# A change to a kernel

A Trainium2 kernel in raw Bass. Each change is traced through the code before it is run; then its result is given, and at the end why.

## The inputs

From the reference program:

~~~python
kernel_name = 'mk_seq_postln_d1_jaxref_r4_2e080e'
_drawn_inputs = setup_inputs
def setup_inputs(seed: int=0):
    np.random.seed(seed)
    _w = jnp.asarray
    def _L0_attn_setup():
        import jax, jax.numpy as jnp
        import numpy as np
        D_MODEL = 512
        N_HEADS = 16
        HEAD_DIM = D_MODEL // N_HEADS
        LN_EPS = 1e-06
        NEG_INF = float('-inf')
        def _layernorm_scale_only(x, scale):
            mean = jnp.mean(x, axis=-1, keepdims=True)
            var = jnp.var(x, axis=-1, keepdims=True)
            return (x - mean) * jax.lax.rsqrt(var + LN_EPS) * scale
        key = jax.random.key(seed)
        ks = jax.random.split(key, 4)
        B, S = (2, 512)
        x = jax.random.normal(ks[0], (B, S, D_MODEL), dtype=jnp.float32)
        Wqkv = jax.random.normal(ks[1], (D_MODEL, 3 * D_MODEL), dtype=jnp.float32) * 0.02
        q_ln_scale = jnp.ones((D_MODEL,), dtype=jnp.float32)
        k_ln_scale = jnp.ones((D_MODEL,), dtype=jnp.float32)
        out_W = jax.random.normal(ks[2], (D_MODEL, D_MODEL), dtype=jnp.float32) * 0.02
        return {'x': x, 'Wqkv': Wqkv, 'q_ln_scale': q_ln_scale, 'k_ln_scale': k_ln_scale, 'out_W': out_W}
    _L0_attn_in = _L0_attn_setup()
    def _L0_ffn_setup():
        import jax, jax.numpy as jnp
        import numpy as np
        ZERO_POINT = 128.0
        def _dequant(wq, scale):
            return (wq.astype(jnp.float32) - ZERO_POINT) * scale[:, None]
        key = jax.random.key(seed)
        ks = jax.random.split(key, 7)
        H, I = (512, 2048)
        B, S = (2, 512)
        hidden_state = jax.random.normal(ks[0], (B, S, H), dtype=jnp.float32)
        gate_w = jax.random.randint(ks[1], (I, H), 0, 64, dtype=jnp.int32)
        up_w = jax.random.randint(ks[2], (I, H), 0, 64, dtype=jnp.int32)
        down_w = jax.random.randint(ks[3], (H, I), 0, 64, dtype=jnp.int32)
        gate_scale = jax.random.uniform(ks[4], (I,), dtype=jnp.float32) * 0.02
        up_scale = jax.random.uniform(ks[5], (I,), dtype=jnp.float32) * 0.02
        down_scale = jax.random.uniform(ks[6], (H,), dtype=jnp.float32) * 0.02
        return {'hidden_state': hidden_state, 'gate_w': gate_w, 'gate_scale': gate_scale, 'up_w': up_w, 'up_scale': up_scale, 'down_w': down_w, 'down_scale': down_scale}
    _L0_ffn_in = _L0_ffn_setup()
    _d = {'L0_attn_x': _L0_attn_in['x'], 'L0_attn_Wqkv': _L0_attn_in['Wqkv'], 'L0_attn_q_ln_scale': _L0_attn_in['q_ln_scale'], 'L0_attn_k_ln_scale': _L0_attn_in['k_ln_scale'], 'L0_attn_out_W': _L0_attn_in['out_W'], 'L0_ffn_gate_w': _L0_ffn_in['gate_w'], 'L0_ffn_gate_scale': _L0_ffn_in['gate_scale'], 'L0_ffn_up_w': _L0_ffn_in['up_w'], 'L0_ffn_up_scale': _L0_ffn_in['up_scale'], 'L0_ffn_down_w': _L0_ffn_in['down_w'], 'L0_ffn_down_scale': _L0_ffn_in['down_scale']}
    _x0 = _d['L0_attn_x']
    _d['L0_attn_x'] = jax.random.normal(jax.random.fold_in(jax.random.key(seed), 1), (1, 4096, 512), dtype=_x0.dtype)
    del _x0
    return _d
def setup_inputs(seed=0):
    import zlib
    import numpy as np
    out = dict(_drawn_inputs(seed))
    spreads = {'L0_attn_q_ln_scale': (1.0, 0.6), 'L0_attn_k_ln_scale': (1.0, 0.6)}
    factors = {}
    for name, (base, spread) in spreads.items():
        noise = np.random.default_rng([zlib.crc32(name.encode()), seed]).standard_normal(out[name].shape)
        drawn = base * np.exp(spread * noise) if base else spread * noise
        out[name] = jnp.asarray(drawn.astype(out[name].dtype))
    for name, factor in factors.items():
        out[name] = (out[name] * factor).astype(out[name].dtype)
    return out
~~~

## The kernel

This version passes the check below. Parts that the changes do not touch are left out, as marked.

~~~python
from contextlib import ExitStack
import concourse.bass as bass
from concourse import mybir
F32 = mybir.dt.float32
F32R = mybir.dt.float32r
BF16 = mybir.dt.bfloat16
I32 = mybir.dt.int32
ALU = mybir.AluOpType
ACT = mybir.ActivationFunctionType
AX = mybir.AxisListType
P = 128
KIB = 1024
S = 4096
D = 512
HEADS = 16
HD = D // HEADS
INNER = 2048
CH = 512
NCH = S // CH
ST = CH // P
DC = D // P
HG = P // HD
NG = HEADS // HG
# ... lines 24 to 30 left out
ROWS = 3 * HD + 2
# ... lines 32 to 38 left out
def key_load(sp, dr, keep, g, j, s):
    for r, src in enumerate(("k_hi", "k_lo", "k_hi")):
        sp.dma_start(keep["keys"][r * HD:(r + 1) * HD, j, :, :].bitcast(F32),
                     dr[src].rearrange("(g h r) s -> g r h s", h=HG, r=HD)[bass.ds(g, 1), :, :, j * CH:(j + 1) * CH]
                     .rearrange("g r h s -> (g r) h s")).then_inc(s, 16)
def one_load(sp, dr, keep, j, s):
    sp.dma_start(keep["keys"][3 * HD:ROWS, j, :, :].bitcast(F32), dr["one_rows"].rearrange("a (h s) -> a h s", h=HG)).then_inc(s, 16)
def query_load(sp, dr, keep, g, ch, b, s):
    for r, src in enumerate(("q_hi", "q_hi", "q_lo")):
        sp.dma_start(keep["queries"][r * HD:(r + 1) * HD, b, :, :].bitcast(F32),
                     dr[src].rearrange("(g h r) s -> g r h s", h=HG, r=HD)[bass.ds(g, 1), :, :, ch * CH:(ch + 1) * CH]
                     .rearrange("g r h s -> (g r) h s")).then_inc(s, 16)
    sp.dma_start(keep["queries"][3 * HD:ROWS, b, :, :].bitcast(F32),
                 dr["shift"].rearrange("a (g h) s -> a g h s", h=HG)[:, bass.ds(g, 1), :, ch * CH:(ch + 1) * CH]
# ... lines 53 to 56 left out
HALF = 2
# ... lines 58 to 60 left out
def ctx_load(sp, dr, keep, n, h):
    sp.dma_start(keep["cp_lo"][:, h, :, :].bitcast(F32),
                 dr["ctx"].rearrange("(g r) s -> r g s", r=P)[:, :, bass.ds(n * CH + h * HC, HC)]).then_inc(keep["ctx_in"][h], 16)
def x_load(sp, io, keep, n, h):
    sp.dma_start(keep["x_res"][:, h, :, :], io["x"].rearrange("(m t p) d -> m p t d", t=HALF, p=P)[bass.ds(n * 2 + h, 1)]
                 .rearrange("m p t d -> (m p) t d")).then_inc(keep["x_res_in"][h], 16)
def inv_load(sp, dr, keep, n):
    for h in range(HG):
        sp.dma_start(keep["y_raw"][h * HD:(h + 1) * HD, :, :],
                     dr["inverse"].rearrange("n (g h) s -> n h g s", h=HG)[bass.ds(n, 1), h, :, :]
                     .to_broadcast([HD, NG, CH])).then_inc(keep["inv_ready"], 16)
def weight_load(sp, dr, keep, to, j):
    sp.dma_start(to.bitcast(F32), dr["wq"].rearrange("(b t) p d -> b p t d", t=ST)[j]).then_inc(keep["weights_in"][j], 16)
def store_chunk(sp, dr, keep, g, ch):
    sp.wait_ge(keep["sums_taken"], NCH * g + ch + 2)
    sp.nop(nofuse=True)
    sp.dma_start(dr["sums"].rearrange("n (g h) s -> n g h s", h=HG)[ch, bass.ds(g, 1), :, :]
                 .rearrange("g h s -> (g h) s"), keep["sums_out"][0:P:HD, ch % 2, :]).then_inc(keep["ctx_stored"][ch % 2], 16)
    sp.wait_ge(keep["ctx_taken"], NCH * g + ch + 2)
    sp.nop(nofuse=True)
    sp.dma_start(dr["ctx"].rearrange("(g r) s -> g r s", r=P)[bass.ds(g, 1), :, ch * CH:(ch + 1) * CH]
                 .rearrange("g r s -> (g r) s"), keep["ctx_out"][:, ch % 2, :]).then_inc(keep["ctx_stored"][ch % 2], 16)
def context(dve, keep, n, h):
    k = HALF * n + h
    cp_hi, cp_lo = keep["cp_hi"], keep["cp_lo"]
    dve.wait_ge(keep["ctx_in"][h], 16 * n + 16)
    if h == 0:
        dve.wait_ge(keep["inv_ready"], 16 * HG * n + 16 * HG)
    scaled = keep["y_raw"][:, :, h * HC:(h + 1) * HC]
    dve.tensor_tensor(scaled, cp_lo[:, h, :, :].bitcast(F32), scaled, ALU.mult).then_inc(keep["c_scaled"], 1)
    dve.wait_ge(keep["c_scaled"], k + 1)
    dve.tensor_copy(cp_hi[:, h, :, :], scaled).then_inc(keep["c_high"], 1)
    dve.wait_ge(keep["c_high"], k + 1)
    dve.tensor_tensor(cp_lo[:, h, :, :], scaled, cp_hi[:, h, :, :].bitcast(F32), ALU.subtract).then_inc(keep["c_ready"], 1)
def project(nc, io, dr, keep):
    ACCS = 4
    NU, NJ = 3 * ST, 2 * DC
    WT = 3 * IC // NCH
    usual = [(st, m) for st in range(ST) for m in range(3)]
    final = [(st, m) for st in range(ST) for m in range(2)] + [(st, 2) for st in range(ST)]
    x_parts = {0: (0,), 1: (1, 2), 2: (3,)}
    def plan(before, after):
        units = usual if after else final
        jobs = [[] for _ in units]
        if before:
            for i in range(NJ):
                jobs[2 + i if after else 1 + i * 6 // (NJ - 1)].append((False, i))
        if not after:
            for i in range(NJ):
                jobs[8 + i // 2].append((True, i))
        return list(zip(units, jobs))
    with ExitStack() as c:
        sb = lambda n, s, d=F32: c.enter_context(nc.sbuf_tensor(n, s, d))
        at = lambda n, s, offset, d=F32: nc.alloc_sbuf_tensor_at(n, s, d, offset=offset)
        sem = lambda n: c.enter_context(nc.semaphore(n))
        keys_at, queries_at = keep["keys_at"], keep["queries_at"]
        w_raw = at("w_raw", [P, DC, 3 * D], keys_at)
        x_raw = at("x_raw", [P, DC, CH], keys_at + 24 * KIB)
        x_hi = at("x_hi", [P, 2, DC, CH], keys_at + 32 * KIB, F32R)
        x_lo = at("x_lo", [P, 2, DC, CH], keys_at + 48 * KIB, F32R)
        ow_raw = at("ow_raw", [P, NG, D], queries_at)
        wq_int = at("wq_int", [P, 2, D], queries_at + 8 * KIB, I32)
        wq_f = at("wq_f", [P, 2, D], queries_at + 12 * KIB)
        part_hi = at("part_hi", [P, 4, CH], queries_at + 16 * KIB, F32R)
        w_hi = sb("w_hi", [P, DC, 3 * D], F32R)
        w_lo = sb("w_lo", [P, DC, 3 * D], F32R)
        normed = sb("normed_qk", [P, 2, 2, ST, D])
        part_lo = at("part_lo", [P, 4, CH], keep["cp_hi_at"], F32R)
        squares = sb("squares", [P, 2, CH], BF16)
        ow_hi, ow_lo = keep["ow_hi"], keep["ow_lo"]
        v_out = sb("v_out", [P, 2, D])
        ident = sb("ident", [P, P])
        select = sb("select", [P, DC, P], BF16)
        stats = sb("stats", [P, 6])
        mv = sb("mv", [P, 2, 2])
        veps = sb("veps", [P, 2])
        rstd = sb("rstd", [P, 2])
        minus_half = sb("minus_half", [P, 1])
        quarter = sb("quarter", [P, DC])
        scales = sb("scales", [P, 2, DC])
        mix = sb("mix", [P, DC])
        mix_root = sb("mix_root", [P, DC])
        norm_max = sb("norm_max", [P, 2, NCH])
        norm_top = sb("norm_top", [P, 2])
        check = sb("check", [P, 2])
        check_top = sb("check_top", [1, 2])
        limits = sb("limits", [1, 2])
        flag_f = sb("flag_f", [1, 2])
        zeros = sb("zeros", [P, 2 * HEADS * S // P // 4])
        one_fill = sb("one_fill", [2 * HG, CH])
        whole = keep["whole"]
        turn = [c.enter_context(nc.psum_tensor(f"turn{i}", [P, 512], F32)) for i in range(2)]
        acc = [c.enter_context(nc.psum_tensor(f"acc{i}", [P, 512], F32)) for i in range(ACCS)]
        norms = [c.enter_context(nc.psum_tensor(f"norms_{n}", [P, 512], F32)) for n in "qk"]
        x_in = [sem(f"x_in{dc}") for dc in range(DC)]
        x_high = sem("x_high")
        x_low = sem("x_low")
        wqkv_in = [keep["weights_in"][3 * dc:3 * dc + 3] for dc in range(DC)]
        w_high_done = sem("w_high_done")
        w_low_done = sem("w_low_done")
        ident_ready = sem("ident_ready")
        scales_ready = sem("scales_ready")
        dconst = sem("dconst")
# ... lines 164 to 174 left out
        sq_ready = sem("sq_ready")
        norms_done = sem("norms_done")
        norms_read = sem("norms_read")
        parts_stored, zero_stored = keep["parts_stored"], keep["zero_stored"]
# ... lines 179 to 187 left out
        block = c.enter_context(nc.Block())
        xs = io["x_t"].rearrange("(c p) s -> c p s", p=P)
        @block.sync
        def _(sp):
            def load_x(n, dc):
                sp.dma_start(x_raw[:, dc, :], xs[dc][:, bass.ds(n * CH, CH)]).then_inc(x_in[dc], 16)
            for dc in range(DC):
                load_x(0, dc)
                for m in range(3):
                    cols = slice(m * D, (m + 1) * D)
                    sp.dma_start(w_raw[:, dc, cols], io["wqkv"][dc * P:(dc + 1) * P, cols]).then_inc(wqkv_in[dc][m], 16)
            sp.dma_start(scales[:, 0, :], io["q_scale"]).then_inc(scales_in, 16)
            sp.dma_start(scales[:, 1, :], io["k_scale"]).then_inc(scales_in, 16)
            sp.wait_ge(dconst, 1)
            for u in range(4):
                sp.dma_start(dr["shift"].rearrange("a h (p u s) -> u (a h p) s", u=4, p=4)[u], zeros[:]).then_inc(zero_stored, 16)
            sp.dma_start(dr["one_rows"].rearrange("a (h s) -> (a h) s", h=HG), one_fill[:]).then_inc(zero_stored, 16)
            sp.dma_start(ow_raw[:], io["out_w"].rearrange("(g r) e -> r g e", r=P)).then_inc(ow_in, 16)
# ... lines 206 to 208 left out
            def load_int(n, e):
                sp.dma_start(wq_int[:, e % 2, :], io["wq"][bass.ds(n * WT + e, 1)].rearrange("a p x -> (a p) x"))\
# ... lines 211 to 216 left out
            def body(n, c, par, before, after, half):
# ... lines 218 to 221 left out
                for u, ((st, m), jobs) in enumerate(plan(before, after)):
# ... lines 223 to 227 left out
                    for own, i in jobs:
                        o = n if own else c
                        sp.wait_ge(high_done, NJ * o + i + 1 + 2)
                        sp.nop(nofuse=True)
                        sp.wait_ge(low_done, NJ * o + i + 1 + 2)
                        sp.nop(nofuse=True)
                        g = i % DC
                        for part, to in ((part_hi, ("q_hi", "k_hi")), (part_lo, ("q_lo", "k_lo"))):
                            sp.dma_start(dr[to[i // DC]][g * P:(g + 1) * P, bass.ds(o * CH, CH)], part[:, i % 4, :].bitcast(F32))\
# ... lines 237 to 246 left out
            def ahead(j):
                if j == 0:
                    sp.wait_ge(w_low_done, 3 * DC)
                    sp.nop(nofuse=True)
                    sp.wait_ge(zero_stored, 80)
# ... lines 252 to 266 left out
        @block.gpsimd
        def _(pool):
# ... lines 269 to 273 left out
            pool.tensor_tensor(mix_root[:], mix[:], quarter[:], ALU.pow).then_inc(scales_ready, 1)
# ... lines 275 to 287 left out
        @block.tensor
        def _(pe):
# ... lines 290 to 302 left out
            def product(bank, par, st, m, dc):
                rows = slice(st * P, (st + 1) * P)
                for a, (x, w) in enumerate(((x_hi, w_hi), (x_hi, w_lo), (x_lo, w_hi))):
                    ins = pe.matmul(bank[:], x[:, par, dc, rows], w[:, dc, m * D:(m + 1) * D],
                                    start=dc == 0 and a == 0, stop=dc == DC - 1 and a == 2)
                return ins
            def unit(n, c, par, units, u):
                st, m = units[u]
                wait_bank(n, c, units, u)
                if u == 0:
                    pe.wait_ge(x_low, DC * n + DC)
                for dc in range(DC):
                    ins = product(acc[u % ACCS], par, st, m, dc)
                ins.then_inc(acc_full, 1)
            def job(o, par, i):
                pe.wait_ge(high_done, NJ * o + i + 1)
                pe.wait_ge(low_done, NJ * o + i + 1)
                pe.wait_ge(qk_normed, 2 * ST * o + 2 * ST)
                for st in range(ST):
                    g = i % DC
                    ins = pe.transpose(turn[i % 2][:, st * P:(st + 1) * P], normed[:, par, i // DC, st, g * P:(g + 1) * P], ident[:])
                ins.then_inc(turned, 1)
            def norm(o, i):
                pe.wait_ge(sq_ready, NJ * o + i + 1)
                if i % DC == 0:
                    pe.wait_ge(norms_read, 2 * o + i // DC + 1)
                g = i % DC
                pe.matmul(norms[i // DC][:], select[:, g, :], squares[:, i % 2, :],
                          start=g == 0, stop=g == DC - 1).then_inc(norms_done, 1)
            def body(n, c, par, before, after, half):
                steps = plan(before, after)
                units = [x for x, _ in steps]
                due = []
                for u, (_, jobs) in enumerate(steps):
                    if before or u >= 3:
                        unit(n, c, par, units, u)
                    elif u == 0:
                        for dc in range(DC):
                            pe.wait_ge(x_low, dc + 1)
                            for m in range(3):
                                pe.wait_ge(w_low_done, 3 * dc + m + 1)
                                ins = product(acc[m], par, 0, m, dc)
                                if dc == DC - 1:
                                    ins.then_inc(acc_full, 1)
                    for own, i in jobs:
                        o = n if own else c
                        job(o, par if own else 1 - par, i)
                        if len(due) > 1:
                            norm(*due.pop(0))
                        due.append((o, i))
                    if not jobs and due:
                        norm(*due.pop(0))
                while due:
                    norm(*due.pop(0))
            pe.wait_ge(ident_ready, 1)
            pe.wait_ge(dconst, 3)
            over_chunks(pe, body)
            pe.wait_ge(high_done, NJ * NCH + 2)
            pe.wait_ge(low_done, NJ * NCH + 2)
            pe.wait_ge(fin, 3)
            for k in range(2):
                ins = pe.transpose(turn[0][0:1, k * P:(k + 1) * P], check[:, k:k + 1], ident[:])
            ins.then_inc(check_turned, 1)
        @block.scalar
        def _(act):
            def high_x(n, par, dc):
                act.wait_ge(x_in[dc], 16 * n + 16)
                act.activation(x_hi[:, par, dc, :], x_raw[:, dc, :], ACT.Copy).then_inc(x_high, 1)
            for dc in range(DC):
                high_x(0, 0, dc)
                for m in range(3):
                    cols = slice(m * D, (m + 1) * D)
                    act.wait_ge(wqkv_in[dc][m], 16)
                    act.activation(w_hi[:, dc, cols], w_raw[:, dc, cols], ACT.Copy).then_inc(w_high_done, 1)
            act.wait_ge(scales_ready, 2)
            act.sem_inc(norms_done, 2)
            def high(o, i):
                act.wait_ge(turned, NJ * o + i + 1)
                b = turn[i % 2]
                act.wait_ge(parts_stored[i % 4], 64 * o + 32 * (i // 4) + 32)
                act.wait_ge(norms_done, NJ * o + i + 1)
                g = i % DC
                act.activation(squares[:, i % 2, :], b[:], ACT.Square, scale=mix_root[:, g:g + 1]).then_inc(sq_ready, 1)
                act.activation(part_hi[:, i % 4, :], b[:], ACT.Copy, scale=scales[:, i // DC, g:g + 1]).then_inc(high_done, 1)
            def take_v(n, u, st):
                act.wait_ge(acc_full, NU * n + u + 1)
                act.wait_ge(v_stored[st % 2], 32 * n + 16 * (st // 2) + 16)
                act.activation(v_out[:, st % 2, :], acc[u % ACCS][:], ACT.Copy).then_inc(v_taken, 1)
            def turn_float(n, e):
                b = e % 2
                act.wait_ge(int_in[b], 16 * (WT // 2) * n + 16 * (e // 2) + 16)
                act.wait_ge(wq_stored[b], 16 * (WT // 2) * n + 16 * (e // 2) + 16)
                act.wait_ge(whole_done, WT * n + e + 1)
                act.activation(wq_f[:, b, :], wq_int[:, b, :], ACT.Copy, bias=-ZERO_POINT).then_inc(floated, 1)
            def body(n, c, par, before, after, half):
                for u, ((st, m), jobs) in enumerate(plan(before, after)):
# ... lines 399 to 408 left out
                    for own, i in jobs:
                        high(n if own else c, i)
                    if u % 2 == 0:
                        turn_float(n, u // 2)
            over_chunks(act, body)
        @block.vector
        def _(dve):
            dve.memset(whole[:], 0.0).then_inc(whole_done, 2)
            dve.memset(minus_half[:], -0.5)
            dve.memset(quarter[:], 0.25)
            dve.memset(limits[:, 0:1], BOUND * BOUND)
            dve.memset(limits[:, 1:2], WHOLE)
            dve.memset(one_fill[:], 1.0)
            dve.memset(zeros[:], 0.0).then_inc(dconst, 1)
            dve.memset(select[:], 0.0).then_inc(dconst, 1)
            dve.wait_ge(dconst, 2)
            for g in range(DC):
                for h in range(HG):
                    ins = dve.memset(select[h * HD:(h + 1) * HD, g, g * HD + h:g * HD + h + 1], 1.0)
            ins.then_inc(dconst, 1)
            def low_x(n, par, dc):
                dve.wait_ge(x_high, DC * n + dc + 1)
                dve.tensor_tensor(x_lo[:, par, dc, :], x_raw[:, dc, :], x_hi[:, par, dc, :].bitcast(F32), ALU.subtract).then_inc(x_low, 1)
            for dc in range(DC):
                low_x(0, 0, dc)
                for m in range(3):
                    cols = slice(m * D, (m + 1) * D)
                    dve.wait_ge(w_high_done, 3 * dc + m + 1)
                    dve.tensor_tensor(w_lo[:, dc, cols], w_raw[:, dc, cols], w_hi[:, dc, cols].bitcast(F32), ALU.subtract)\
                       .then_inc(w_low_done, 1)
            dve.wait_ge(scales_in, 32)
            root_hd = float(HD) ** -0.5
            dve.tensor_tensor(mix[:], scales[:, 0, :], scales[:, 1, :], ALU.mult).then_inc(vstat, 1)
            dve.wait_ge(vstat, 1)
            dve.tensor_scalar(mix_root[:], mix[:], root_hd, None, ALU.mult).then_inc(vstat, 1)
            dve.wait_ge(vstat, 2)
            dve.tensor_tensor(mix[:], mix_root[:], mix_root[:], ALU.mult).then_inc(dconst, 1)
            dve.tensor_scalar(scales[:, 0, :], scales[:, 0, :], root_hd, None, ALU.mult).then_inc(scales_ready, 1)
            dve.sem_inc(norms_read, 2)
            def low(o, i):
                g = i % DC
                dve.wait_ge(high_done, NJ * o + i + 1 + 2)
# ... lines 451 to 453 left out
                dve.wait_ge(acc_full, NU * n + u + 1)
                k = 2 * (2 * st + i) + 2
                dve.bn_stats(stats[:], acc[u % ACCS][:]).then_inc(vstat, 1)
                dve.wait_ge(vstat, 4 * ST * n + k + 1)
                dve.nop(nofuse=True)
                dve.bn_aggr(mv[:, i, :], stats[:]).then_inc(vstat, 1)
                dve.wait_ge(vstat, 4 * ST * n + k + 2)
                dve.tensor_scalar(veps[:, i:i + 1], mv[:, i, 1:2], QK_EPS, None, ALU.add).then_inc(var_ready, 1)
            def apply(n, par, u, st, i):
                dve.wait_ge(rstd_ready, 2 * ST * n + 2 * st + i + 1)
                dve.tensor_scalar(normed[:, par, i, st, :], acc[u % ACCS][:], mv[:, i, 0:1], rstd[:, i:i + 1],
                                  ALU.subtract, ALU.mult).then_inc(qk_normed, 1)
            def top(o, i):
                dve.wait_ge(norms_done, NJ * o + DC * (i + 1) + 2)
                dve.tensor_reduce(norm_max[:, i, bass.ds(o, 1)], norms[i][:], AX.X, ALU.max).then_inc(norms_read, 1)
            def widest(n, e):
                dve.wait_ge(floated, WT * n + e + 1)
                dve.tensor_reduce(whole[:, bass.ds(n * WT + e, 1)], wq_f[:, e % 2, :], AX.X, ALU.max, apply_absolute_value=True).then_inc(whole_done, 1)
            def body(n, c, par, before, after, half):
                steps = plan(before, after)
                waiting = []
                tops = []
                for u, ((st, m), jobs) in enumerate(steps):
                    if m < 2:
                        measure(n, u, st, m)
                    for w in waiting:
                        apply(*w)
# ... lines 481 to 488 left out
                    for own, i in jobs:
                        low(n if own else c, i)
                        if i % DC == DC - 1:
                            tops.append((n if own else c, i // DC, u + 3))
# ... lines 493 to 496 left out
            over_chunks(dve, body)
            dve.wait_ge(whole_done, 2 + WT * NCH)
            dve.tensor_reduce(check[:, 1:2], whole[:], AX.X, ALU.max).then_inc(fin, 1)
            dve.wait_ge(norms_read, 2 + 2 * NCH)
            dve.tensor_reduce(norm_top[:], norm_max[:], AX.X, ALU.max).then_inc(fin, 1)
            dve.wait_ge(fin, 2)
            dve.tensor_tensor(check[:, 0:1], norm_top[:, 0:1], norm_top[:, 1:2], ALU.mult).then_inc(fin, 1)
            dve.wait_ge(check_turned, 1)
            dve.tensor_reduce(check_top[:], turn[0][0:1, 0:2 * P].rearrange("a (k p) -> a k p", k=2), AX.X, ALU.max).then_inc(fin, 1)
            dve.wait_ge(fin, 4)
            dve.tensor_tensor(flag_f[:], check_top[:], limits[:], ALU.is_gt).then_inc(fin, 1)
            dve.wait_ge(fin, 5)
            dve.tensor_copy(keep["flags"][0:1, 0:2], flag_f[:]).then_inc(fin, 1)
def attend(nc, io, dr, keep):
    LAG = 3
    TOTAL_LAG = 3
    PB = 6
    RING = 3
    RUN_FROM, RUN_TO = 4, 3
    PE_SUMS = 11
    steps = []
    for ch in range(NCH):
        short, full = list(range(ST * ch, ST * (ch + 1))), list(range(ST * ch))
        while short or full:
            steps += [(ch, q.pop(0)) for q in (short, full) if q]
    NS = len(steps)
    first = [next(t for t in range(NS) if steps[t][0] == ch) for ch in range(NCH)]
    last = [x - 1 for x in first[1:] + [NS]]
# ... lines 525 to 550 left out
    for t, (ch, kb) in enumerate(steps):
        alone = ch < 2 or place(t) < RUN_FROM or last[ch] - t < RUN_TO - 1
        want = 2 * (t + LAG) + 2 if alone else 2 * t + (6, 7, 5)[(place(t) - RUN_FROM) % 3]
        scored_before.append(max([want] + scored_before[-1:]))
    taken_behind = {scored_before[last[ch]] - 2: ch for ch in range(NCH)}
    with ExitStack() as c:
        sb = lambda n, s, d=F32: c.enter_context(nc.sbuf_tensor(n, s, d))
        sem = lambda n: c.enter_context(nc.semaphore(n))
        keys, queries = keep["keys"], keep["queries"]
        values = sb("values", [P, KB - ST, P])
        probs = sb("probs", [P, PB, HG, CH])
        total = sb("total", [P, 2, HG, CH])
        ones = sb("ones", [P, HD])
        ctx_out, sums_out = keep["ctx_out"], keep["sums_out"]
        FLAT = HG * CH // P
        flat = sb("flat", [P, FLAT])
        flat_inv = sb("flat_inv", [P, FLAT])
        score = [c.enter_context(nc.psum_tensor(f"score{i}", [P, 2, CH], F32)) for i in range(RING)]
        ctx = c.enter_context(nc.psum_tensor("ctx_acc", [P, CH], F32))
        sums = c.enter_context(nc.psum_tensor("sums_acc", [P, CH], F32))
# ... lines 571 to 579 left out
        ctx_taken, sums_taken, ctx_stored = keep["ctx_taken"], keep["sums_taken"], keep["ctx_stored"]
        flat_in = sem("flat_in")
        inverted = sem("inverted")
        inverse_stored = sem("inverse_stored")
        g_in = sem("g_in")
        g_again = sem("g_again")
        g_scored = sem("g_scored")
        g_copied = sem("g_copied")
        g_masked = sem("g_masked")
        g_read = sem("g_read")
        g_top = sem("g_top")
        g_turned = sem("g_turned")
        g_split = sem("g_split")
        g_out = sem("g_out")
        g_ident = sem("g_ident")
        block = c.enter_context(nc.Block())
        units = [(ch, h, qt, kc) for ch in range(NCH) for h in range(HG) for qt in range(ST) for kc in range(ch + 1)]
        NU = len(units)
        edges = [u for u, (ch, _, _, kc) in enumerate(units) if kc == ch]
        g_copy = total[:, 0, 0:2, :]
        g_part = total[:, 1, 0, 0:NCH]
        g_max = total[:, 1, 1, 0:P]
        g_idt = total[:, 1, 2, 0:P]
        g_hi = probs[:, 0, 0, 0:P].bitcast(F32R)
        g_lo = probs[:, 0, 1, 0:P].bitcast(F32R)
        g_full = probs[:, 0, 2, 0:P]
        def value(kb):
            return keep["first_values"][:, kb, :] if kb < ST else values[:, kb - ST, :]
        @block.sync
        def _(sp):
# ... lines 610 to 615 left out
            with sp.If(general):
# ... lines 617 to 622 left out
                with sp.Fori(0, NG) as g:
# ... lines 624 to 635 left out
                    for a, part in ((0, g_hi), (1, g_lo)):
                        sp.dma_start(dr["shift"].rearrange("a (g h) (t q) -> a g (h t) q", h=HG, q=P)[a][bass.ds(g, 1)]
# ... lines 638 to 643 left out
            def group(g, before):
# ... lines 645 to 683 left out
                sp.dma_start(flat[:], dr["sums"].rearrange("n (g h) (u s) -> n g h u s", h=HG, s=FLAT)[0, bass.ds(g, 1)]
                             .rearrange("g h u s -> (g h u) s")).then_inc(flat_in, 16)
                if g == NG - 1:
# ... lines 687 to 690 left out
                    for h in range(HALF):
                        x_load(sp, io, keep, 0, h)
# ... lines 693 to 695 left out
                sp.dma_start(dr["inverse"].rearrange("n (g h) (u s) -> n g h u s", h=HG, s=FLAT)[0, bass.ds(g, 1)]
                             .rearrange("g h u s -> (g h u) s"), flat_inv[:]).then_inc(inverse_stored, 16)
            group(0, None)
            sp.dma_start(keep["gate_scale"][:], io["gate_scale"]).then_inc(keep["small_in"], 16)
            sp.dma_start(keep["up_scale"][:], io["up_scale"]).then_inc(keep["small_in"], 16)
            sp.dma_start(keep["whole"][:], io["down_scale"].rearrange("(a h) -> a h", a=1).to_broadcast([P, D]))\
# ... lines 702 to 715 left out
        @block.gpsimd
        def _(pool):
            general = pool.value_load(keep["flags"][0:1, 0:1], min_val=0, max_val=1)
            with pool.If(general):
# ... lines 720 to 725 left out
                with pool.Fori(0, NG) as g:
                    for e, u in enumerate(edges):
# ... lines 728 to 730 left out
                        pool.affine_select(out=g_copy[:, e % 2, :], in_=g_copy[:, e % 2, :], compare_op=ALU.is_ge,
                                           fill=-3.0e38, base=qt * P, pattern=[[-1, CH]], channel_multiplier=1)\
                            .then_inc(g_masked, 1)
            for g in range(NG):
                for t in range(NS):
                    if diagonal(t):
# ... lines 737 to 739 left out
                        pool.affine_select(out=view, in_=view, compare_op=ALU.is_ge, fill=0.0, base=0,
                                           pattern=[[0, HG], [1, P]], channel_multiplier=-1).then_inc(masked, 1)
        @block.tensor
        def _(pe):
# ... lines 744 to 762 left out
            def scores(g, u):
# ... lines 764 to 771 left out
                for i in range(2):
                    h = 2 * p + i
                    ins = pe.matmul(score[u % RING][:, i, cut(t):], keys[0:ROWS, kb // ST, h, kb % ST * P:(kb % ST + 1) * P],
                                    queries[0:ROWS, q_buffer[ch], h, cut(t):], start=True, stop=True)
                ins.then_inc(scored, 1)
            def weigh(g, t):
# ... lines 778 to 786 left out
                for h in range(HG):
                    ins = pe.matmul(ctx[h * HD:(h + 1) * HD, n0:], value(kb)[:, h * HD:(h + 1) * HD],
                                    probs[:, t % PB, h, n0:], start=t in first, stop=t in last)
                if by_pe(t):
# ... lines 791 to 793 left out
                    for h in range(HG):
                        ins = pe.matmul(sums[h * HD:(h + 1) * HD, n0:], ones[:], probs[:, t % PB, h, n0:],
                                        start=opens, stop=False)
                ins.then_inc(valued, 1)
            def sum_total(g, ch):
# ... lines 799 to 802 left out
                for h in range(HG):
                    ins = pe.matmul(sums[h * HD:(h + 1) * HD, :], ones[:], total[:, ch % 2, h, :], start=opens, stop=True)
                ins.then_inc(totaled, 1)
# ... lines 806 to 825 left out
        @block.scalar
# ... lines 827 to 857 left out
        @block.vector
        def _(dve):
# ... lines 860 to 893 left out
            for g in range(NG):
                for t in range(NS):
# ... lines 896 to 907 left out
                            dve.tensor_tensor(into, probs[:, (t - 1) % PB, :, cut(t):], now, ALU.add).then_inc(added, 2)
                        else:
                            dve.wait_ge(totaled, NCH * g + ch + 1)
                            dve.tensor_copy(total[:, 0, :, 0:P], probs[:, t % PB, :, 0:P]).then_inc(begun, 1)
                    if t == first[NCH - 1] + 2 * ST:
                        dve.wait_ge(flat_in, 16 * g + 16)
                        dve.wait_ge(inverse_stored, 16 * g + 16)
                        dve.reciprocal(flat_inv[:], flat[:]).then_inc(inverted, 1)
                    if t - TOTAL_LAG - 1 in last:
                        take_sums(g, last.index(t - TOTAL_LAG - 1))
                    elif g and t == TOTAL_LAG:
                        take_sums(g - 1, NCH - 1)
            take_sums(NG - 1, NCH - 1)
def finish(nc, io, dr, keep):
    full = [("ic", i) for i in range(9)] + [("o", 0), ("ic", 9), ("ic", 10), ("o", 1), ("ic", 11), ("ic", 12), ("ic", 13),
                                            ("t", 0), ("ic", 14), ("t", 1), ("ic", 15)]
    short = [x for x in full if x[0] == "ic"]
    NJ, NHEAD = len(full), HALF
    FREE = 2
    with ExitStack() as c:
        sb = lambda n, s, d=F32: c.enter_context(nc.sbuf_tensor(n, s, d))
        sem = lambda n: c.enter_context(nc.semaphore(n))
        at = lambda n, s, offset, d=F32: nc.alloc_sbuf_tensor_at(n, s, d, offset=offset)
        w_front = keep["w_front"]
        w_back = sb("w_back", [P, 3 * IC - FRONT * ST, D], F32R)
        ow_hi, ow_lo = keep["ow_hi"], keep["ow_lo"]
        xt_hi = sb("xt_hi", [P, 2, DC, CH], F32R)
        xt_lo = sb("xt_lo", [P, 2, DC, CH], F32R)
        x1 = [sb("x1", [P, ST, D]), keep["x1_late"]]
        x_in, cp_hi, cp_lo, y_raw = keep["x_res"], keep["cp_hi"], keep["cp_lo"], keep["y_raw"]
        hidden = at("hidden", [P, 2, CH], keep["queries_at"] + 16 * KIB)
        h_hi = at("h_hi", [P, 2, CH], keep["queries_at"] + 20 * KIB, F32R)
        h_lo = [at("h_lo0", [P, CH], keep["values_at"], F32R), sb("h_lo1", [P, CH], F32R)]
# ... lines 941 to 951 left out
        slot = [[c.enter_context(nc.psum_tensor(f"slot{s}{b}", [P, CH], F32)) for b in range(2)] for s in range(2)]
        y = [c.enter_context(nc.psum_tensor(f"y{st}", [P, D], F32)) for st in range(ST)]
# ... lines 954 to 965 left out
        head_scaled, head_high, head_ready = sem("head_scaled"), sem("head_high"), sem("head_ready")
# ... lines 967 to 974 left out
        gated = sem("gated")
        h_high = sem("h_high")
        h_ready = sem("h_ready")
        downed = sem("downed")
        y_taken = sem("y_taken")
        y_scaled = sem("y_scaled")
        out_stored = [sem(f"out_stored{b}") for b in range(2)]
        summed = [sem(f"summed{k}") for k in range(2)]
        measured = [sem(f"measured{k}") for k in range(2)]
        averaged = [sem(f"averaged{k}") for k in range(2)]
        var_ready = [sem(f"var_ready3{k}") for k in range(2)]
        rooted = [sem(f"rooted{k}") for k in range(2)]
        normed = [sem(f"normed{k}") for k in range(2)]
        block = c.enter_context(nc.Block())
        def start(n):
            return NHEAD + NJ * n
        def t_end(n):
            return NHEAD if isinstance(n, int) and n == 0 else start(n - 1) + full.index(("t", 1)) + 1
        def tile_of(xt, par, st):
            return xt[:, par, :, st * P:(st + 1) * P]
        def chunks_of(bank):
            return bank[:].rearrange("p (c r) -> p c r", c=DC)
        def tile(i, k):
            j = 3 * i + k
            return w_front[:, j, :] if j < FRONT * ST else w_back[:, j - FRONT * ST, :]
        FLAT = CH * HEADS // P
        REST = slice(0, FLAT * (NCH - 1))
        def flat_rest(name):
            return dr[name].rearrange("n h (u s) -> (h u) n s", s=FLAT)[:, 1:, :]
        @block.sync
        def _(sp):
# ... lines 1006 to 1013 left out
            def store(n, par, st):
                sp.wait_ge(normed[1], ST * n + st + 1)
                sp.nop(nofuse=True)
                sp.dma_start(io["out"].rearrange("(m p) d -> m p d", p=P)[bass.ds(n * ST + st, 1)]
                             .rearrange("m p d -> (m p) d"), x1[par][:, st, :]).then_inc(out_stored[par], 16)
            def body(n, c, par, before, after, pairs):
                if after:
                    for h in range(2):
                        sp.wait_ge(half_used, HALF * (n + 1) + h + 1)
                        ctx_load(sp, dr, keep, n + 1, h)
                        x_load(sp, io, keep, n + 1, h)
# ... lines 1025 to 1039 left out
        @block.gpsimd
# ... lines 1041 to 1072 left out
        @block.tensor
        def _(pe):
            pe.sem_inc(slot_free, FREE)
            wide = pe.value_load(keep["flags"][0:1, 1:2], min_val=0, max_val=1)
            def out_rows(bank, h, q):
                first = True
                for g in range(NG):
                    for a, w in ((cp_hi, ow_hi), (cp_hi, ow_lo), (cp_lo, ow_hi)):
                        ins = pe.matmul(bank[:], a[:, h, g, q * P:(q + 1) * P], w[:, g, :],
                                        start=first, stop=g == NG - 1 and a is cp_lo)
                        first = False
                return ins
            def project_out(j, pos, n, h):
                pe.wait_ge(slot_free, j + 1)
                pe.wait_ge(c_ready, HALF * n + h + 1)
                for q in range(HALF):
                    ins = out_rows(slot[pos % 2][q], h, q)
                ins.then_inc(slot_full, 1)
            def head():
# ... lines 1092 to 1094 left out
                def turn(st):
                    pe.wait_ge(normed[0], st + 1)
                    for dc in range(DC):
                        ins = pe.transpose(slot[st // HALF][st % HALF][:, dc * P:(dc + 1) * P],
                                           x1[0][:, st, dc * P:(dc + 1) * P], ident[:])
                    ins.then_inc(slot_full if st % HALF else head_turned, 1)
# ... lines 1101 to 1107 left out
            def transpose(j, pos, n, par, p):
                pe.wait_ge(slot_free, j + 1)
                pe.wait_ge(normed[0], ST * n + HALF * p + HALF)
                for q in range(HALF):
                    for dc in range(DC):
                        ins = pe.transpose(slot[pos % 2][q][:, dc * P:(dc + 1) * P],
                                           x1[par][:, HALF * p + q, dc * P:(dc + 1) * P], ident[:])
                ins.then_inc(slot_full, 1)
            def program(v):
                def gate_up(j, pos, n, par, i, first_chunk):
# ... lines 1118 to 1123 left out
                    for q in range(2):
                        w = tile(i, q)
                        for dc in range(DC):
                            for a, x in enumerate((xt_hi, xt_lo)):
                                ins = pe.matmul(slot[pos % 2][q][:], v(w[:, dc * P:(dc + 1) * P]), v(x[:, par, dc, :]),
                                                start=dc == 0 and a == 0, stop=dc == DC - 1 and a == 1)
                    ins.then_inc(slot_full, 1)
                def down(n, i, first_chunk):
# ... lines 1132 to 1134 left out
                    for st in range(ST):
                        for a, x in enumerate((h_hi[:, i % 2, :], h_lo[i % 2])):
                            ins = pe.matmul(y[st][:], v(x[:, st * P:(st + 1) * P]), v(tile(i, 2)),
                                            start=i == 0 and a == 0, stop=i == IC - 1 and a == 1)
                    ins.then_inc(downed, 1)
# ... lines 1140 to 1156 left out
                for st in range(ST):
                    for a, x in enumerate((h_hi[:, i % 2, :], h_lo[i % 2])):
                        ins = pe.matmul(y[st][:], v(x[:, st * P:(st + 1) * P]), v(tile(i, 2)), start=False, stop=a == 1)
                    ins.then_inc(y_done, 1)
# ... lines 1161 to 1164 left out
        @block.scalar
        def _(act):
# ... lines 1167 to 1176 left out
            def body(n, c, par, before, after, pairs):
                for pos, (kind, i) in enumerate(full if after else short):
# ... lines 1179 to 1183 left out
                    elif kind == "ic":
                        act.wait_ge(slot_full, j + 1)
                        act.wait_ge(h_ready, IC * n + i + 1)
                        act.activation(hidden[:, i % 2, :], slot[pos % 2][0][:], ACT.Silu,
                                       scale=gate_scale[:, i:i + 1]).then_inc(gated, 1)
# ... lines 1189 to 1196 left out
            for st in range(ST):
                rows = x1[1][:, st, :]
                act.wait_ge(shifted, st + 1)
                act.activation(rows, rows, ACT.Identity, bias=less_mean[:, st:st + 1], scale=rstd[:, 1, st:st + 1]).then_inc(normed[1], 1)
        @block.vector
        def _(dve):
# ... lines 1203 to 1207 left out
            def norm_begin(k, n, par, st, eps):
                rows = x1[par][:, st, :]
                at = ST * n + st + 1
                dve.wait_ge(summed[k], at)
                dve.bn_stats(stats[:, k, :], rows).then_inc(measured[k], 1)
                dve.wait_ge(measured[k], at)
                dve.nop(nofuse=True)
                dve.bn_aggr(mv[:, k, st, :], stats[:, k, :]).then_inc(averaged[k], 1)
                dve.wait_ge(averaged[k], at)
# ... lines 1217 to 1222 left out
            def residual(j, pos, n, par, h, stored):
# ... lines 1224 to 1227 left out
                for q in range(HALF):
                    ins = dve.tensor_tensor(x1[par][:, h * HALF + q, :], slot[pos % 2][q][:], x_in[:, h, q, :], ALU.add)
                    ins.then_inc(summed[0], 1)
# ... lines 1231 to 1235 left out
            def low(j, pos, n, par, p):
                for q in range(HALF):
                    st = HALF * p + q
                    dve.wait_ge(high_ready, ST * n + st + 1)
                    ins = dve.tensor_tensor(tile_of(xt_lo, par, st), chunks_of(slot[pos % 2][q]),
                                            tile_of(xt_hi, par, st).bitcast(F32), ALU.subtract)
                ins.then_inc(slot_free, 1)
# ... lines 1243 to 1281 left out
            def low_rows(st):
                dve.wait_ge(high_ready, st + 1)
                ins = dve.tensor_tensor(tile_of(xt_lo, 0, st), chunks_of(slot[st // HALF][st % HALF]),
                                        tile_of(xt_hi, 0, st).bitcast(F32), ALU.subtract)
                if st % HALF:
                    ins.then_inc(slot_free, 1)
            def head_context(st):
                h, rows = st // HALF, slice(st % HALF * P, (st % HALF + 1) * P)
                dve.wait_ge(keep["ctx_in"][h], 16)
                dve.wait_ge(keep["inv_ready"], 16 * HG)
# ... lines 1292 to 1330 left out
def build(nc, io):
    def scratch(name, shape, dt):
        return nc.dram_tensor(name, shape, dt, kind="Internal").ap()
    dr = {
# ... lines 1335 to 1337 left out
        "shift": scratch("shift", (2, HEADS, S), F32), "one_rows": scratch("one_rows", (2, HG * CH), F32),
        "ctx": scratch("ctx", (D, S), F32),
        "sums": scratch("sums", (NCH, HEADS, CH), F32),
        "inverse": scratch("inverse", (NCH, HEADS, CH), F32),
        "wq": scratch("wq_float", (3 * IC, P, D), F32),
    }
    with ExitStack() as c:
        sb = lambda n, s, d: c.enter_context(nc.sbuf_tensor(n, s, d))
        sem = lambda n: c.enter_context(nc.semaphore(n))
        keep = {
# ... lines 1348 to 1357 left out
            "ctx_taken": sem("ctx_taken"), "sums_taken": sem("sums_taken"),
            "zero_stored": sem("zero_stored"), "ctx_stored": [sem(f"ctx_stored{b}") for b in range(2)],
        }
        base = (nc.sbuf_base + 31) // 32 * 32
        with ExitStack() as both:
            keep["keys"] = both.enter_context(nc.sbuf_tensor("keys", [P, NCH, HG, CH], F32R))
            keep["queries"] = both.enter_context(nc.sbuf_tensor("queries", [P, 3, HG, CH], F32R))
            keep["first_values"] = both.enter_context(nc.sbuf_tensor("first_values", [P, ST, P], F32))
            keep["cp_hi"] = both.enter_context(nc.sbuf_tensor("cp_hi", [P, HALF, NG, HC], F32R))
            at = lambda n, s, offset, d=F32: nc.alloc_sbuf_tensor_at(n, s, d, offset=offset)
            keys_at, queries_at = base, base + 64 * KIB
            keep.update(keys_at=keys_at, queries_at=queries_at, values_at=queries_at + 24 * KIB, cp_hi_at=queries_at + 26 * KIB)
            keep["w_front"] = at("w_front", [P, FRONT * ST, D], keys_at, F32R)
            keep["y_raw"] = at("y_raw", [P, ST, D], keys_at + 56 * KIB)
            keep["cp_lo"] = at("cp_lo", [P, HALF, NG, HC], queries_at, F32R)
            keep["x_res"] = at("x_res", [P, HALF, HALF, D], queries_at + 8 * KIB)
            project(nc, io, dr, keep)
            late_at = (nc.sbuf_base + 31) // 32 * 32
            with ExitStack() as last:
                keep["ctx_out"] = last.enter_context(nc.sbuf_tensor("ctx_out", [P, 2, CH], F32))
                keep["sums_out"] = last.enter_context(nc.sbuf_tensor("sums_out", [P, 2, CH], F32))
                keep["x1_late"] = at("x1_late", [P, ST, D], late_at)
                attend(nc, io, dr, keep)
                finish(nc, io, dr, keep)
def kernel(**inputs):
    import numpy as np
    import concourse.bacc as bacc
    from concourse.bass_utils import run_bass_kernel_spmd
    x, wqkv, q_scale, k_scale, out_w, gate_w, gate_scale, up_w, up_scale, down_w, down_scale = (
        np.asarray(inputs[n]) for n in NAMES)
    x = x.reshape(S, D)
    gate, up = (w.reshape(IC, P, DC, P).transpose(0, 3, 2, 1).reshape(IC, 1, P, D) for w in (gate_w, up_w))
    down = down_w.T.reshape(IC, 1, P, D)
    laid = {
        "x": x, "x_t": x.T, "wqkv": wqkv, "out_w": out_w, "down_scale": down_scale,
        "q_scale": q_scale.reshape(DC, P).T, "k_scale": k_scale.reshape(DC, P).T,
        "gate_scale": gate_scale.reshape(IC, P).T, "up_scale": up_scale.reshape(IC, P).T,
# ... lines 1395 to 1397 left out
    arrays, io = {}, {}
    for name, a in laid.items():
        a = np.ascontiguousarray(a)
        arrays[f"in_{name}"] = a
        io[name] = nc.dram_tensor(f"in_{name}", a.shape, mybir.dt.from_np(a.dtype), kind="ExternalInput").ap()
    io["out"] = nc.dram_tensor("out_y", (S, D), F32, kind="ExternalOutput").ap()
    build(nc, io)
    r = run_bass_kernel_spmd(nc, [arrays], core_ids=[0])
    return r.results[0]["out_y"].reshape(1, S, D)
~~~

## The check

Each version is built for the chip and then run in the instruction-level simulator with its race detector on. The run must end, and the outputs must be finite and agree with the reference within bounds. A version can fail by a data race, a semaphore race, a deadlock, NaN or inf, wrong values, a read of memory that it has not written, or a refusal by the build. The simulator fills memory that was never written with NaN and refuses most reads of bytes that still belong to an earlier tile.

## Change 1, to the kernel above

~~~diff
--- before.py
+++ after.py
@@ -507,7 +507,7 @@
             dve.tensor_tensor(flag_f[:], check_top[:], limits[:], ALU.is_gt).then_inc(fin, 1)
             dve.wait_ge(fin, 5)
             dve.tensor_copy(keep["flags"][0:1, 0:2], flag_f[:]).then_inc(fin, 1)
-def attend(nc, io, dr, keep):
+def attend(nc, io, dr, keep, block):
     LAG = 3
     TOTAL_LAG = 3
     PB = 6
@@ -592,7 +592,6 @@
         g_split = sem("g_split")
         g_out = sem("g_out")
         g_ident = sem("g_ident")
-        block = c.enter_context(nc.Block())
         units = [(ch, h, qt, kc) for ch in range(NCH) for h in range(HG) for qt in range(ST) for kc in range(ch + 1)]
         NU = len(units)
         edges = [u for u, (ch, _, _, kc) in enumerate(units) if kc == ch]
@@ -918,7 +917,7 @@
                     elif g and t == TOTAL_LAG:
                         take_sums(g - 1, NCH - 1)
             take_sums(NG - 1, NCH - 1)
-def finish(nc, io, dr, keep):
+def finish(nc, io, dr, keep, block):
     full = [("ic", i) for i in range(9)] + [("o", 0), ("ic", 9), ("ic", 10), ("o", 1), ("ic", 11), ("ic", 12), ("ic", 13),
                                             ("t", 0), ("ic", 14), ("t", 1), ("ic", 15)]
     short = [x for x in full if x[0] == "ic"]
@@ -985,7 +984,6 @@
         var_ready = [sem(f"var_ready3{k}") for k in range(2)]
         rooted = [sem(f"rooted{k}") for k in range(2)]
         normed = [sem(f"normed{k}") for k in range(2)]
-        block = c.enter_context(nc.Block())
         def start(n):
             return NHEAD + NJ * n
         def t_end(n):
@@ -1377,8 +1375,9 @@
                 keep["ctx_out"] = last.enter_context(nc.sbuf_tensor("ctx_out", [P, 2, CH], F32))
                 keep["sums_out"] = last.enter_context(nc.sbuf_tensor("sums_out", [P, 2, CH], F32))
                 keep["x1_late"] = at("x1_late", [P, ST, D], late_at)
-                attend(nc, io, dr, keep)
-                finish(nc, io, dr, keep)
+                with nc.Block() as block:
+                    attend(nc, io, dr, keep, block)
+                    finish(nc, io, dr, keep, block)
 def kernel(**inputs):
     import numpy as np
     import concourse.bacc as bacc
~~~

### Trace

1. The hunks, in diff order.
   - `attend` takes a `block` argument.
   - `block = c.enter_context(nc.Block())` leaves `attend`. It stood after all of `attend`'s semaphores, SBUF tensors and PSUM tensors.
   - `finish` takes `block`.
   - `finish` loses its own `nc.Block()`.
   - `build` opens one `with nc.Block() as block:` around both calls. `project` keeps its own block. No buffer, shape, index, wait or increment is edited.

2. Lifetimes before the change. In `attend`, `c` holds semaphores, SBUF, PSUM and, entered last, the block. An ExitStack leaves in reverse order, so the block closed before `values`, `probs`, `total`, `score`, `ctx` and `sums` were given back. After the change `c` leaves `attend` while the block is still open, and `finish` then allocates from the same space. Every engine meets `finish`'s section straight after its own `attend` section. Only semaphores order the phases now.

3. Do the two phases share SBUF? `attend` allocates `values` as [P, KB - ST, P]. With 32 key blocks that is 28*128*4 = 14336 bytes per partition. `probs` takes 6*4*512*4 = 49152, `total` takes 16384, then `ones`, `flat` and `flat_inv` follow. `finish` enters `w_back`, `xt_hi`, `xt_lo` and `x1` after the same `ctx_out` and `sums_out`. `w_back` has 48 - 4*FRONT tiles of 2048 bytes. `w_front` starts at `keys_at` and `y_raw` at +56 KiB, so if those stay apart, FRONT is at most 7 and `w_back` is at least 20 tiles, 40960 bytes. It therefore covers `values` and about 26 KiB of `probs`. `xt_hi` and `xt_lo`, 16 KiB each, follow. The overlap is real.

4. Do they share PSUM? `score0..2` have two banks each, six in all, with `ctx` and `sums` as the other two. `finish` has four slot banks and four `y` banks. All eight are reused. PE reaches `project_out` through `slot_free` and `c_ready`; `c_ready` comes from the context path, fed by `ctx_in` and `inv_ready`. DVE enters `finish` only after `take_sums(NG - 1, NCH - 1)`, so work depending on new DVE results follows the last sums. Slot writes gated that way look ordered after the last probabilities. This path does not by itself show a bank conflict.

5. What of engines without such a gate? Pool's last `attend` work is an `affine_select` with `masked` for the last diagonal step. PE must still run `weigh(g, t)` on that result and later steps, reading `value(kb)` and `probs[:, t % PB]`. ACT likewise leaves when its own stream ends. An SBUF write by Pool in `finish` needs a wait on the final PE read if it lands on bytes that PE still reads. Pool's `finish` section is left out, so its first access cannot be named.

6. DMA on SP. The last group's load, `inverse` store and prefetches are issued before `finish`. The `inverse` store reads `flat_inv` asynchronously. Passing it on the queue does not show that it has completed: the Trainium skill says a DMA has landed only at its full completion count. Early `w_back` loads must follow the last PE reads of `values` and `probs`. A final `store_chunk(..., NG - 1, NCH - 1)` would wait for `sums_taken` and `ctx_taken` at 8*3 + 7 + 2 = 33, which would cover much of this on SP. Its place and the weight loads are left out.

7. The persistent overlay. `x1_late` occupies `late_at`, the 8 KiB of `ctx_out` plus `sums_out`. Their last stores increment the kept `ctx_stored` semaphores. So this overlay has a plausible chain. It is less exposed than the temporary buffers.

8. Semaphores. `pe.sem_inc(slot_free, FREE)` starts counting at entry, and `slot_free >= j + 1` expects a zero start. `attend`'s semaphores are released while engines may still wait on them. If numbers are reused or cleared there, an increment or clear can meet an old wait. The printed code does not show how release works, so a semaphore race stays possible. Two `@block.sync` sections in one block are also new; their acceptance is not shown.

9. Weighing. The removed block end stood between eight reused banks, more than 70 KiB of reused SBUF, and engines leaving `attend` at different times. Kept semaphores order the main context data, but nothing printed protects every temporary reader against the first new writer. The likeliest first failure is an unordered access in SBUF reused from `probs`, `values` or their neighbours, by `w_back` or a constant written early. A semaphore race from reused numbers ranks second and a build refusal third. A pass would need the left-out waits to cover every engine.

Verdict before the run: it fails with a data race (chance of passing: 14 in 100).

### Result

The version failed with a data race.

~~~text
PsumBankConflict: PSUM bank conflict (core 0): PE WRITE(y2) and the earlier Activation READ(ctx_acc) both use PSUM bank 6, partitions 0-31, and nothing orders them: the earlier instruction is Activation instruction #1437 and engine PE is only synchronized with Activation instructions through #1436.
Prior Instruction I-19242 : ACT Activation wait:S[ctx_stored1]>=512 out=[dt.float32@ctx_out_set+512:[[1024, 128], [1, 512]]] in=[dt.float32@ctx_acc_set:[[512, 128], [1, 512]], 0, 1, 0] func=ActivationFunctionType.Copy  update:S[ctx_taken]++1
Current Instruction I-26412 :  PE Matmult wait:S[head_ready]>=2 out=[dt.float32@y2_set:[[512, 128], [1, 512]]] in=[dt.float32r@ow_hi_set:[[2048, 128], [1, 512]], dt.float32r@cp_hi_set+1024:[[2048, 128], [1, 128]]] start_tensor_calc=True stop_tensor_calc=False tile_size=(128, 128) tile_position=(0, 0) 
~~~

## Why change 1 failed

Another version passed the same check. Against the failing version (the hunks that bear on the fault; 8 others are left out):

~~~diff
--- before.py
+++ after.py
@@ -507,7 +511,7 @@
             dve.tensor_tensor(flag_f[:], check_top[:], limits[:], ALU.is_gt).then_inc(fin, 1)
             dve.wait_ge(fin, 5)
             dve.tensor_copy(keep["flags"][0:1, 0:2], flag_f[:]).then_inc(fin, 1)
-def attend(nc, io, dr, keep, block):
+def attend(nc, io, dr, keep):
     LAG = 3
     TOTAL_LAG = 3
     PB = 6
@@ -592,6 +596,7 @@
         g_split = sem("g_split")
         g_out = sem("g_out")
         g_ident = sem("g_ident")
+        block = c.enter_context(nc.Block())
         units = [(ch, h, qt, kc) for ch in range(NCH) for h in range(HG) for qt in range(ST) for kc in range(ch + 1)]
         NU = len(units)
         edges = [u for u, (ch, _, _, kc) in enumerate(units) if kc == ch]
@@ -917,7 +922,7 @@
                     elif g and t == TOTAL_LAG:
                         take_sums(g - 1, NCH - 1)
             take_sums(NG - 1, NCH - 1)
-def finish(nc, io, dr, keep, block):
+def finish(nc, io, dr, keep):
     full = [("ic", i) for i in range(9)] + [("o", 0), ("ic", 9), ("ic", 10), ("o", 1), ("ic", 11), ("ic", 12), ("ic", 13),
                                             ("t", 0), ("ic", 14), ("t", 1), ("ic", 15)]
     short = [x for x in full if x[0] == "ic"]
@@ -984,6 +989,7 @@
         var_ready = [sem(f"var_ready3{k}") for k in range(2)]
         rooted = [sem(f"rooted{k}") for k in range(2)]
         normed = [sem(f"normed{k}") for k in range(2)]
+        block = c.enter_context(nc.Block())
         def start(n):
             return NHEAD + NJ * n
         def t_end(n):
@@ -1375,9 +1381,8 @@
                 keep["ctx_out"] = last.enter_context(nc.sbuf_tensor("ctx_out", [P, 2, CH], F32))
                 keep["sums_out"] = last.enter_context(nc.sbuf_tensor("sums_out", [P, 2, CH], F32))
                 keep["x1_late"] = at("x1_late", [P, ST, D], late_at)
-                with nc.Block() as block:
-                    attend(nc, io, dr, keep, block)
-                    finish(nc, io, dr, keep, block)
+                attend(nc, io, dr, keep)
+                finish(nc, io, dr, keep)
 def kernel(**inputs):
     import numpy as np
     import concourse.bacc as bacc
~~~

Banks: `score` takes six, so `ctx_acc` is bank 6 and `sums_acc` bank 7. `finish` takes four `slot` banks, then `y0` to `y3`, so `y2` is bank 6 again.

ACT's last copy from `ctx_acc` to `ctx_out` waits on `ctx_stored1` >= 512 and increments `ctx_taken`. The printed reader of that count is SP's `store_chunk`. With one shared block, PE runs on into `finish`, where its matmul into `y2` waits for `head_ready` >= 2. The printed start of `head_context` waits for `ctx_in` and `inv_ready`; that chain does not carry the last copy. PE has therefore seen ACT only through #1436, and the read is #1437.

The rule in the message is that accesses to one bank and partitions by two engines must be ordered. Hunks 9 to 13 restore a separate `nc.Block()` per phase, entered last in `c` and so closed before the banks are given back. That block end protected the same lines in the starting kernel; that it joins the engines is inferred from the results. It is a cure; the other hunks are not printed here, but the starting kernel passed with these same block lines.

A chip is exposed too. The Trainium skill's PSUM page says the hardware does not arbitrate: an overlap raises `PSUM_COLLISION` with wrong reads. An earlier PE write would replace context not yet copied. Whether they meet in time was not run.

The trace in hindsight. The forecast was right, but with the wrong pair: step 9 expected "an unordered access in SBUF", while the message names PSUM bank 6. Steps 2 and 9 decided it by seeing that the removed block end left only semaphores between reused memory.

Step 4 is incomplete in "This path does not by itself show a bank conflict": following DVE's last `take_sums` does not order PE after ACT's `ctx_acc` copy. Its eight-bank count is right, yet `y2` was not matched with `ctx_acc`.

Steps 5 and 6 rested on left-out lines. Step 6's 33 recounts correctly, but it is a wait on SP. Step 8's doubt about build acceptance is settled: the build took two sections in one block. Its semaphore race was not reported; in the passing version each block closes before its semaphores are released.

To carry over. When a block boundary between phases is removed, map every PSUM bank of the new phase onto its old tensor, and look for a wait that carries each old bank's last reader, on whichever engine, to the new bank's first writer.
